# Two group-normalized self-attention layers with residuals over a batch of images

A Trainium2 kernel in raw Bass, and a series of changes to it. Each change is traced through the code, then its result is given.

A unit of the loop in `over_units` is one layer on one image: group normalization, projections, eight attention heads, output projection and residual; its normalization, values and first queries and keys are made in the prologue or while the unit before it runs. The operands of projections and scores are split into high and low `F32R` parts, and the listed fills alternate between the two `work` banks in the order of `unit_items`. The tensor engine fills PSUM, the scalar engine takes exponentials and the high parts of q, k and the head outputs, the vector engine takes statistics, maxima, low parts and normalization, the pool engine splits weights and shares the sums, and the sync engine issues the DMAs. Images pass between units through `state` in DRAM, with `resid` as a ring of three buffers. Order across engines comes from semaphores; inside the loop their thresholds are `Count` formulas in the unit number `u`.

## The inputs

The reference program's inputs, by name, type and shape:

~~~text
x: float32 [8, 512, 32, 32]
L0_conv_norm_w: float32 [512]
L0_conv_norm_b: float32 [512]
L0_conv_qkv_w: float32 [1536, 512]
L0_conv_qkv_b: float32 [1536]
L0_conv_proj_w: float32 [512, 512]
L0_conv_proj_b: float32 [512]
L1_conv_gn_w: float32 [512]
L1_conv_gn_b: float32 [512]
L1_conv_proj_w: float32 [1536, 512]
L1_conv_proj_b: float32 [1536]
L1_conv_out_w: float32 [512, 512]
L1_conv_out_b: float32 [512]
~~~

## The kernel

This version passes the check below.

~~~python
from contextlib import ExitStack
import concourse.bass as bass
import concourse.mybir as mybir
F32 = mybir.dt.float32
F32R = mybir.dt.float32r
ALU = mybir.AluOpType
ACT = mybir.ActivationFunctionType
AX = mybir.AxisListType
C, T = 512, 1024
HEADS, D = 8, 64
P = 128
KT = C // P
JT = T // P
NH = 512
HALVES = T // NH
PAIRS = HEADS // 2
GROUP = C // 32
EPS = 1e-5
SCALE = 1.0 / 8.0
GAMMA, BETA = 0, 4
AHEAD = 11
OWN = 17
BV, BO = 9, 13
STACK = [0, 2, 0, 1, 0, 2, 0, 1]
QK1, QK2, QK3, QK0, WV0, WV1, WO0, WO1 = range(8)
CHUNKS = 8
SLOT = [0, 1, 2, 0, 1, 2, 0, 1]
CHUNK_ROW = {QK0: 0, QK1: 1, QK2: 2, QK3: 3, WV0: 4, WV1: 5, WO0: 6, WO1: 7}
QK_CHUNK = [QK0, QK1, QK2, QK3]
PRO_CHUNKS = [QK0, WV0, WV1]
PRO = len(PRO_CHUNKS)
DRAINED_BY = {"q": "dve", "k": "dve", "max": "dve", "mrow": "act", "den": "act",
              "gm": "dve", "gv": "dve", "v": "act", "out": "dve"}
FOR_ACT, FOR_DVE = ("q", "k", "mrow", "den", "v"), ("max", "gm", "gv", "out")
def qk_items(pair):
    return [(kind, pair, n) for kind in "qk" for n in range(HALVES)]
def max_items(head):
    return [("max", head, i) for i in range(JT * HALVES)]
def spread(items, counts):
    out, at = [], 0
    for c in counts:
        out.append(items[at:at + c])
        at += c
    assert at == len(items)
    return out
STATS_AT = {(4, 4): 0, (4, 6): 1, (5, 6): 2, (6, 0): 3}
GROUP_AT = {(4, 5): [("gm", 0)], (4, 7): [("gv", 0), ("gm", 1)], (5, 1): [("gv", 1)],
            (5, 7): [("gm", 2)], (6, 1): [("gv", 2), ("gm", 3)], (6, 3): [("gv", 3)]}
APPLY_AT = {(5, 2): 0, (5, 3): 1, (6, 2): 2, (6, 4): 3}
RSTD_AT = {(4, 2): [0], (5, 0): [1], (6, 0): [2, 3]}
def unit_steps(last):
    steps = [[[] for _ in range(JT)] for _ in range(HEADS)]
    for h in range(HEADS):
        if h > 0:
            steps[h][1].append(("den", h - 1, 0))
        if last and h == HEADS - 1:
            continue
        if h % 2:
            qk = qk_items((h + 1) // 2)
            steps[h][0] += qk[:2]
            steps[h][1] += qk[2:]
            mx = spread(max_items(h + 1), [0, 0, 4, 3, 3, 3, 3, 0])
        else:
            mx = spread(max_items(h + 1), [3, 3, 2, 2, 2, 2, 2, 0])
        for j in range(JT):
            steps[h][j] += mx[j]
        steps[h][JT - 1] += [("mrow", h + 1, n) for n in range(HALVES)]
    if not last:
        for (h, j), group in GROUP_AT.items():
            steps[h][j] = [(kind, kt, 0) for kind, kt in group] + steps[h][j]
    return steps
def unit_tail(last):
    tail = [("den", HEADS - 1, 0)]
    if not last:
        tail += [("v", t, 0) for t in range(JT)]
    return tail + [("out", m, n) for m in range(KT) for n in range(HALVES)]
def unit_items(last):
    return [i for row in unit_steps(last) for step in row for i in step] + unit_tail(last)
def prologue_items():
    items = []
    for kt in range(KT):
        items += [("gm", kt, 0), ("gv", kt, 0)]
    items += qk_items(0) + [("v", t, 0) for t in range(JT)] + max_items(0) + [("mrow", 0, n) for n in range(HALVES)]
    return items
def drained(items, who):
    return sum(DRAINED_BY[k] == who for k, _, _ in items)
def per_unit(items, kinds):
    return sum(k in kinds for k, _, _ in items)
class Count:
    def __init__(self, first, each):
        self.first, self.each = first, each
    def after(self, u, n):
        return u * self.each + (self.first + n)
def build(nc, x, weights, params, state, units, images):
    loop_items, pro_items = unit_items(False), prologue_items()
    assert len(loop_items) % 2 == 0 and len(pro_items) % 2 == 0
    DRAINED = {who: Count(drained(pro_items, who), drained(loop_items, who)) for who in ("dve", "act")}
    FILLED = {who: Count(per_unit(pro_items, kinds), per_unit(loop_items, kinds))
              for who, kinds in (("act", FOR_ACT), ("dve", FOR_DVE))}
    QKS = Count(4, 16)
    STEPS = Count(0, HEADS * JT)
    ADDS = Count(0, 3 * HEADS)
    HEADC = Count(0, HEADS)
    MAXC = Count(1, HEADS)
    MROWS = Count(2, 2 * HEADS)
    CHUNKC = Count(PRO, CHUNKS)
    GN = Count(KT, KT)
    RESIDS = [Count(0, 16 * len(range(b, KT * HALVES, 3))) for b in range(3)]
    STORES = [Count(16 * len(range(b, images, 3)), RESIDS[b].each) for b in range(3)]
    assert images >= 3
    ctx = ExitStack()
    def sb(name, shape, dt=F32):
        return ctx.enter_context(nc.sbuf_tensor(name, shape, dt))
    def pb(name, shape):
        return ctx.enter_context(nc.psum_tensor(name, shape, F32))
    def sem(name):
        return ctx.enter_context(nc.semaphore(name))
    with ctx:
        x_tile = [sb(f"x_tile{i}", [P, T]) for i in range(2)]
        h_hi = sb("h_hi", [P, KT, T], F32R)
        h_lo = sb("h_lo", [P, KT, T], F32R)
        v_sb = sb("v_sb", [P, JT, C])
        w_stage = [sb(f"w_stage{i}", [P, 1024]) for i in range(2)]
        w_hi = sb("w_hi", [P, 3, 1024], F32R)
        w_lo = sb("w_lo", [P, 3, 1024], F32R)
        q_hh = [sb(f"q_hh{i}", [P, T], F32R) for i in range(3)]
        q_lm = [sb(f"q_lm{i}", [D + 1, T], F32R) for i in range(3)]
        k_hl = [sb(f"k_hl{i}", [P, T], F32R) for i in range(3)]
        k_h1 = [sb(f"k_h1{i}", [D + 1, T], F32R) for i in range(3)]
        probs = [sb(f"probs{i}", [P, T]) for i in range(4)]
        sum_dve = sb("sum_dve", [P, T])
        sum_pool = sb("sum_pool", [P, T])
        dens = sb("dens", [P, NH])
        o_nat = sb("o_nat", [P, T])
        o_hi = sb("o_hi", [P, PAIRS, T], F32R)
        o_lo = sb("o_lo", [P, PAIRS, T], F32R)
        resid = [sb(f"resid{i}", [P, NH]) for i in range(3)]
        ahead = sb("ahead", [P, AHEAD])
        own = sb("own", [P, OWN])
        ident = sb("ident", [P, P])
        ident_r = sb("ident_r", [P, P], F32R)
        group_avg = sb("group_avg", [P, P])
        ones = sb("ones", [P, D])
        mx = sb("mx", [P, JT, HALVES])
        mcol = sb("mcol", [P, JT], F32R)
        stats = sb("stats", [P, HALVES, 6])
        meanvar = sb("meanvar", [P, 2])
        gmean = [sb(f"gmean{i}", [P, 1]) for i in range(2)]
        spread_sq = sb("spread_sq", [P, 1])
        veps = [sb(f"veps{i}", [P, 1]) for i in range(2)]
        rstd = [sb(f"rstd{i}", [P, 1]) for i in range(2)]
        gain = sb("gain", [P, 1])
        minus_half = sb("minus_half", [P, 1])
        pace = sb("pace", [P, 1])
        pool_pace = sb("pool_pace", [P, 1])
        s_ps = [pb(f"s_ps{i}", [P, T]) for i in range(2)]
        work = [pb(f"work{i}", [P, NH]) for i in range(2)]
        o_ps = [pb(f"o_ps{i}", [P, NH]) for i in range(2)]
        x_loaded = [sem(f"x_loaded{i}") for i in range(2)]
        w_loaded = [sem(f"w_loaded{i}") for i in range(2)]
        resid_loaded = [sem(f"resid_loaded{i}") for i in range(3)]
        ahead_loaded = sem("ahead_loaded")
        own_loaded = sem("own_loaded")
        stored = [sem(f"stored{i}") for i in range(3)]
        filled = {"act": sem("filled_for_act"), "dve": sem("filled_for_dve")}
        scores_made = sem("scores_made")
        values_used = sem("values_used")
        act_drained = sem("act_drained")
        hi_made = sem("hi_made")
        exps_done = sem("exps_done")
        o_hi_made = sem("o_hi_made")
        dve_drained = sem("dve_drained")
        gn_scaled = sem("gn_scaled")
        h_hi_made = sem("h_hi_made")
        consts_dve = sem("consts_dve")
        adds_dve = sem("adds_dve")
        maxima_made = sem("maxima_made")
        recips_made = sem("recips_made")
        o_normed = sem("o_normed")
        o_lo_made = sem("o_lo_made")
        mx_parts = sem("mx_parts")
        stats_parts = sem("stats_parts")
        spread_steps = sem("spread_steps")
        gains_made = sem("gains_made")
        stats_made = sem("stats_made")
        spread_made = sem("spread_made")
        h_made = sem("h_made")
        consts_pool = sem("consts_pool")
        masks = sem("masks")
        adds_pool = sem("adds_pool")
        w_hi_made = sem("w_hi_made")
        w_split = sem("w_split")
        rstd_made = sem("rstd_made")
        block = ctx.enter_context(nc.Block())
        def w_tiles(chunk):
            n = 2 if chunk in (WV0, WV1) else 4
            return (w_hi[:, SLOT[chunk], :].rearrange("p (k c) -> p k c", k=n),
                    w_lo[:, SLOT[chunk], :].rearrange("p (k c) -> p k c", k=n))
        def qk_params(kind, pair):
            if pair == 0:
                return ahead, 8 + (kind == "k")
            return own, 3 * (pair - 1) + (kind == "k")
        def over_units(eng, body):
            if units > 1:
                with eng.Fori(0, units - 1) as u:
                    body(u, False)
            body(units - 1, True)
        @block.sync
        def _(sp):
            def load_chunk(n, nth, row, first):
                if not first:
                    sp.wait_ge(w_split, nth)
                sp.dma_start(w_stage[n][:, :], row).then_inc(w_loaded[n], 16)
            sp.dma_start(ahead[:, :], params[0, :, 0:AHEAD]).then_inc(ahead_loaded, 16)
            for kt in range(2):
                sp.dma_start(x_tile[kt][:, :], x[0, kt * P:(kt + 1) * P, :]).then_inc(x_loaded[kt], 16)
            for n in range(2):
                load_chunk((n + 1) % 2, n, weights[0, CHUNK_ROW[PRO_CHUNKS[n]]], True)
            for kt in range(2, KT):
                sp.wait_ge(h_made, kt - 1)
                sp.dma_start(x_tile[kt % 2][:, :], x[0, kt * P:(kt + 1) * P, :]).then_inc(x_loaded[kt % 2], 16)
            load_chunk(1, 1, weights[0, CHUNK_ROW[PRO_CHUNKS[2]]], False)
            for b in range(images):
                sp.dma_start(state[b], x[b]).then_inc(stored[b % 3], 16)
            def unit(u, last):
                def held(value):
                    return value if isinstance(value, int) else sp.snap(value)
                layer, here, made = held(u // images), held(u + 0), held(u + images)
                if not last:
                    after, nxt = held((u + 1) // images), held(u + 1)
                items = unit_items(last)
                splits = [held(CHUNKC.after(u, i - 1)) for i in range(CHUNKS if not last else QK3 + 3)]
                gn_done = [held(GN.after(u, k)) for k in range(3)] if not last else []
                outs = [held(DRAINED["dve"].after(u, drained(items[:items.index(("out", m, n)) + 1], "dve")))
                        for m in range(KT) for n in range(HALVES)]
                stores = [held(STORES[i % 3].after(u, 16 * (i // 3 + 1))) for i in range(KT * HALVES)]
                earlier = [held(STORES[b].after(u, 0)) for b in range(3)]
                def chunk(i):
                    of = after if i in (QK0, WV0, WV1) else layer
                    load_chunk(i % 2, splits[i], weights[of, CHUNK_ROW[i]], False)
                def x_load(kt):
                    sp.dma_start(x_tile[kt % 2][:, :], state[nxt, kt * P:(kt + 1) * P, :]).then_inc(x_loaded[kt % 2], 16)
                def rows(m, n):
                    return (slice(m * P, (m + 1) * P), slice(n * NH, (n + 1) * NH))
                chunk(QK1)
                sp.dma_start(own[:, :], params[layer, :, AHEAD:]).then_inc(own_loaded, 16)
                chunk(QK2)
                chunk(QK3)
                if not last:
                    chunk(QK0)
                    for b in range(3):
                        sp.wait_ge(stored[b], earlier[b])
                    sp.dma_start(ahead[:, :], params[after, :, 0:AHEAD]).then_inc(ahead_loaded, 16)
                    sp.wait_ge(h_made, gn_done[0])
                    x_load(0)
                    x_load(1)
                    chunk(WV0)
                    chunk(WV1)
                    sp.wait_ge(h_made, gn_done[1])
                    x_load(2)
                    sp.wait_ge(h_made, gn_done[2])
                    x_load(3)
                    chunk(WO0)
                    chunk(WO1)
                else:
                    for n, i in enumerate((WO0, WO1)):
                        sp.wait_ge(w_split, splits[QK3 + 1 + n])
                        sp.dma_start(w_stage[(QK3 + 1 + n) % 2][:, :], weights[layer, CHUNK_ROW[i]]).then_inc(
                            w_loaded[(QK3 + 1 + n) % 2], 16)
                def load(i):
                    if i >= 3:
                        sp.wait_ge(stored[i % 3], stores[i - 3])
                    r, c = rows(*divmod(i, HALVES))
                    sp.dma_start(resid[i % 3][:, :], state[here, r, c]).then_inc(resid_loaded[i % 3], 16)
                if last:
                    for b in range(3):
                        sp.wait_ge(stored[b], earlier[b])
                load(0)
                load(1)
                for i in range(KT * HALVES):
                    if i + 2 < KT * HALVES:
                        load(i + 2)
                    r, c = rows(*divmod(i, HALVES))
                    sp.wait_ge(dve_drained, outs[i])
                    sp.dma_start(state[made, r, c], resid[i % 3][:, :]).then_inc(stored[i % 3], 16)
                if last:
                    for i in range(KT * HALVES - 3, KT * HALVES):
                        sp.wait_ge(stored[i % 3], stores[i])
            over_units(sp, unit)
        @block.gpsimd
        def _(pool):
            nc.gpsimd.memset(ident[:, :], 0.0).then_inc(masks, 1)
            nc.gpsimd.memset(group_avg[:, :], 1.0 / GROUP).then_inc(masks, 1)
            nc.gpsimd.memset(ones[:, :], 1.0).then_inc(consts_pool, 1)
            nc.gpsimd.memset(minus_half[:, :], -0.5).then_inc(consts_pool, 1)
            pool.wait_ge(masks, 2)
            nc.gpsimd.affine_select(out=ident[:, :], in_=ident[:, :], compare_op=ALU.not_equal, fill=1.0,
                                    base=0, pattern=[[-1, P]], channel_multiplier=1).then_inc(consts_pool, 1)
            by_group = group_avg[:, :].rearrange("p (g c) -> p g c", c=GROUP)
            nc.gpsimd.affine_select(out=by_group, in_=by_group, compare_op=ALU.is_ge, fill=0.0, base=0,
                                    pattern=[[-GROUP, P // GROUP], [0, GROUP]], channel_multiplier=1).then_inc(masks, 1)
            pool.wait_ge(masks, 3)
            nc.gpsimd.affine_select(out=by_group, in_=by_group, compare_op=ALU.is_ge, fill=0.0, base=GROUP - 1,
                                    pattern=[[GROUP, P // GROUP], [0, GROUP]], channel_multiplier=-1).then_inc(consts_pool, 1)
            pool.wait_ge(consts_pool, 4)
            def split(chunk, stage, nth, loads):
                pool.wait_ge(w_loaded[stage], loads)
                nc.gpsimd.tensor_tensor(pool_pace[:, :], minus_half[:, :], minus_half[:, :], ALU.add)
                nc.gpsimd.tensor_copy(w_hi[:, SLOT[chunk], :], w_stage[stage][:, :]).then_inc(w_hi_made, 1)
                pool.wait_ge(w_hi_made, nth + 1)
                nc.gpsimd.tensor_tensor(w_lo[:, SLOT[chunk], :], w_stage[stage][:, :],
                                        w_hi[:, SLOT[chunk], :].bitcast(F32), ALU.subtract).then_inc(w_split, 1)
            def rstd_of(kt, drained_to):
                pool.wait_ge(dve_drained, drained_to)
                nc.gpsimd.tensor_tensor(rstd[kt % 2][:, :], veps[kt % 2][:, :], minus_half[:, :], ALU.pow).then_inc(rstd_made, 1)
            split(QK0, 1, 0, 16)
            split(WV0, 0, 1, 16)
            for kt in range(KT):
                rstd_of(kt, drained(pro_items[:pro_items.index(("gv", kt, 0)) + 1], "dve"))
            split(WV1, 1, 2, 32)
            def unit(u, last):
                items = unit_items(last)
                def split_here(i, place=None):
                    place = i if place is None else place
                    stage = place % 2
                    loads = Count(16 * (1 + stage), 64).after(u, 16 * (place // 2 + 1))
                    if i in (QK1, QK2, QK3):
                        pool.wait_ge(filled["act"], FILLED["act"].after(u, 0))
                        pool.wait_ge(filled["dve"], FILLED["dve"].after(u, 0))
                    else:
                        user = {QK0: ("k", 1, 1), WV0: ("k", 2, 1), WV1: ("k", 3, 1),
                                WO0: ("k", 1 if last else 4, 1), WO1: ("k", 2, 1) if last else ("v", JT - 1, 0)}[i]
                        upto = items[:items.index(user) + 1]
                        pool.wait_ge(filled["act"], FILLED["act"].after(u, per_unit(upto, FOR_ACT)))
                    split(i, stage, CHUNKC.after(u, place), loads)
                def add(h, k):
                    j = 2 * k + 3
                    if k == 0 and h > 0:
                        upto = items[:items.index(("den", h - 1, 0)) + 1]
                        pool.wait_ge(filled["act"], FILLED["act"].after(u, per_unit(upto, FOR_ACT)))
                    if k > 0:
                        pool.wait_ge(adds_pool, ADDS.after(u, 3 * h + k))
                    pool.wait_ge(exps_done, STEPS.after(u, h * JT + j + 1))
                    first = probs[1] if k == 0 else sum_pool
                    nc.gpsimd.tensor_tensor(sum_pool[:, :], first[:, :], probs[j % 4][:, :], ALU.add).then_inc(adds_pool, 1)
                before = {0: QK1, 1: QK2, 2: QK3}
                if not last:
                    before.update({3: QK0, 4: WV0, 6: WV1})
                for h in range(HEADS):
                    if h in before:
                        split_here(before[h])
                    for k in range(3):
                        if not last:
                            for kt in RSTD_AT.get((h, k), []):
                                upto = items[:items.index(("gv", kt, 0)) + 1]
                                rstd_of(kt, DRAINED["dve"].after(u, drained(upto, "dve")))
                        add(h, k)
                if not last:
                    split_here(WO0)
                    split_here(WO1)
                else:
                    split_here(WO0, QK3 + 1)
                    split_here(WO1, QK3 + 2)
            over_units(pool, unit)
        @block.scalar
        def _(act):
            def filled_of(kinds_items, item):
                upto = kinds_items[:kinds_items.index(item) + 1]
                return per_unit(upto, FOR_ACT)
            def qk_hi(item, bank, heads, col, par):
                kind, _, n = item
                for half, s in enumerate(heads):
                    rows = slice(half * D, (half + 1) * D)
                    src, bias = work[bank][rows, :], par[rows, col:col + 1]
                    cols = slice(n * NH, (n + 1) * NH)
                    if kind == "q":
                        outs = (q_hh[s][0:D, cols], q_hh[s][D:P, cols])
                    else:
                        outs = (k_hl[s][0:D, cols], k_h1[s][0:D, cols])
                    for k, out in enumerate(outs):
                        done = nc.scalar.activation(out, src, ACT.Identity, bias=bias)
                        if half == 1 and k == 1:
                            done.then_inc(hi_made, 1)
            def mrow(item, bank, s):
                n = item[2]
                nc.scalar.activation(q_lm[s][D:D + 1, n * NH:(n + 1) * NH], work[bank][0:1, :], ACT.Copy,
                                     scale=-1.0).then_inc(act_drained, 1)
            def take(items, item, at):
                kind, a, n = item
                bank = items.index(item) % 2
                act.wait_ge(filled["act"], at(filled_of(items, item)))
                if kind in "qk":
                    pair = a % PAIRS
                    par, col = qk_params(kind, pair)
                    qk_hi(item, bank, (STACK[2 * pair], STACK[2 * pair + 1]), col, par)
                elif kind == "mrow":
                    mrow(item, bank, STACK[a % HEADS])
                elif kind == "den":
                    nc.scalar.copy(dens[:, :], work[bank][:, :]).then_inc(act_drained, 1)
                else:
                    nc.scalar.copy(v_sb[:, a, :], work[bank][:, :]).then_inc(act_drained, 1)
            act.wait_ge(ahead_loaded, 16)
            for item in pro_items:
                if item[0] in FOR_ACT:
                    take(pro_items, item, lambda n: n)
            def unit(u, last):
                items, steps = unit_items(last), unit_steps(last)
                def at(n):
                    return FILLED["act"].after(u, n)
                def o_high(h):
                    rows = slice(h % 2 * D, (h % 2 + 1) * D)
                    act.wait_ge(o_normed, HEADC.after(u, h + 1))
                    nc.scalar.activation(o_hi[rows, h // 2, :], o_nat[rows, :], ACT.Identity,
                                         bias=own[rows, BV + h // 2:BV + h // 2 + 1]).then_inc(o_hi_made, 1)
                def exp(h, j):
                    act.wait_ge(scores_made, STEPS.after(u, h * JT + j + 1))
                    if h > 0 or j >= 4:
                        act.wait_ge(values_used, STEPS.after(u, h * JT + j - 3))
                        mine = adds_pool if j % 2 else adds_dve
                        need = {4: 3 * h + 1, 5: 3 * h + 1, 0: 3 * h - 1, 1: 3 * h - 1, 2: 3 * h, 3: 3 * h}.get(j)
                        if need is not None:
                            act.wait_ge(mine, ADDS.after(u, need))
                    nc.scalar.activation(probs[j % 4][:, :], s_ps[j % 2][:, :], ACT.Exp, scale=SCALE).then_inc(exps_done, 1)
                for h in range(HEADS):
                    if h == 1:
                        act.wait_ge(own_loaded, Count(0, 16).after(u, 16))
                    if h == HEADS - 1 and not last:
                        act.wait_ge(ahead_loaded, Count(16, 16).after(u, 16))
                    for j in range(JT):
                        if j < JT - 1:
                            exp(h, j)
                        for item in steps[h][j]:
                            if item[0] in ("q", "k", "mrow", "den"):
                                take(items, item, at)
                        if j == JT - 1:
                            exp(h, j)
                        if j == 7 and h > 0:
                            o_high(h - 1)
                for item in unit_tail(last):
                    if item[0] in ("den", "v"):
                        take(items, item, at)
                    if item == ("v", 1, 0):
                        o_high(HEADS - 1)
                if last:
                    o_high(HEADS - 1)
            over_units(act, unit)
        @block.vector
        def _(dve):
            v = nc.vector
            def filled_of(items, item):
                upto = items[:items.index(item) + 1]
                return per_unit(upto, FOR_DVE)
            def qks_of(items, item):
                upto = items[:items.index(item) + 1]
                return per_unit(upto, ("q", "k"))
            def qk_lo(item, bank, heads, col, par):
                kind, _, n = item
                cols = slice(n * NH, (n + 1) * NH)
                for half, s in enumerate(heads):
                    rows = slice(half * D, (half + 1) * D)
                    src = work[bank][rows, :]
                    if kind == "q":
                        hi, bias, out = q_hh[s][rows, cols], par[rows, col:col + 1], q_lm[s][0:D, cols]
                    else:
                        hi, bias, out = k_hl[s][0:D, cols], par[0:D, col + half:col + half + 1], k_hl[s][D:P, cols]
                    done = v.scalar_tensor_tensor(out=out, in0=src, scalar=bias, in1=hi.bitcast(F32),
                                                  op0=ALU.add, op1=ALU.subtract)
                done.then_inc(dve_drained, 1)
            def gn_stats(kt, nth_load, nth):
                dve.wait_ge(x_loaded[kt % 2], nth_load)
                for n in range(HALVES):
                    v.bn_stats(stats[:, n, :], x_tile[kt % 2][:, n * NH:(n + 1) * NH]).then_inc(stats_parts, 1)
                dve.wait_ge(stats_parts, 2 * nth + 2)
                v.memset(pace[:, :], 0.0)
                v.bn_aggr(meanvar[:, :], stats[:, :, :]).then_inc(stats_made, 1)
            def gn_mean(kt, bank, nth):
                v.tensor_tensor(spread_sq[:, :], meanvar[:, 0:1], work[bank][:, 0:1], ALU.subtract).then_inc(spread_steps, 1)
                v.tensor_copy(gmean[kt % 2][:, :], work[bank][:, 0:1]).then_inc(dve_drained, 1)
                dve.wait_ge(spread_steps, 2 * nth + 1)
                v.tensor_tensor(spread_sq[:, :], spread_sq[:, :], spread_sq[:, :], ALU.mult).then_inc(spread_steps, 1)
                dve.wait_ge(spread_steps, 2 * nth + 2)
                v.tensor_tensor(spread_sq[:, :], spread_sq[:, :], meanvar[:, 1:2], ALU.add).then_inc(spread_made, 1)
            def gn_var(kt, bank):
                done = v.tensor_scalar(veps[kt % 2][:, :], work[bank][:, 0:1], EPS, None, ALU.add)
                done.then_inc(dve_drained, 1)
            def gn_apply(kt, nth):
                dve.wait_ge(rstd_made, nth + 1)
                v.tensor_tensor(gain[:, :], rstd[kt % 2][:, :], ahead[:, GAMMA + kt:GAMMA + kt + 1], ALU.mult).then_inc(gains_made, 1)
                dve.wait_ge(gains_made, nth + 1)
                v.tensor_scalar(x_tile[kt % 2][:, :], x_tile[kt % 2][:, :], gmean[kt % 2][:, :], gain[:, :],
                                ALU.subtract, ALU.mult).then_inc(gn_scaled, 1)
                beta = ahead[:, BETA + kt:BETA + kt + 1]
                dve.wait_ge(gn_scaled, nth + 1)
                v.tensor_scalar(h_hi[:, kt, :], x_tile[kt % 2][:, :], beta, None, ALU.add).then_inc(h_hi_made, 1)
                dve.wait_ge(h_hi_made, nth + 1)
                v.scalar_tensor_tensor(out=h_lo[:, kt, :], in0=x_tile[kt % 2][:, :], scalar=beta,
                                       in1=h_hi[:, kt, :].bitcast(F32), op0=ALU.add, op1=ALU.subtract).then_inc(h_made, 1)
            def maximum(item, bank, nth_head):
                t, n = divmod(item[2], HALVES)
                ins = v.reduce_max(mx[:, t, n:n + 1], work[bank][:, :], axis=AX.X)
                ins.then_inc(dve_drained, 1)
            def maxima(drained_to, nth):
                dve.wait_ge(dve_drained, drained_to)
                v.tensor_tensor(mcol[:, :], mx[:, :, 0], mx[:, :, 1], ALU.max).then_inc(maxima_made, 1)
            def take(items, item, at, u):
                kind, a, n = item
                bank = items.index(item) % 2
                upto = drained(items[:items.index(item) + 1], "dve")
                if kind in "qk":
                    pair = a % PAIRS
                    par, col = qk_params(kind, pair)
                    dve.wait_ge(hi_made, at("qk", qks_of(items, item)))
                    qk_lo(item, bank, (STACK[2 * pair], STACK[2 * pair + 1]), col, par)
                    return
                dve.wait_ge(filled["dve"], at("filled", filled_of(items, item)))
                if kind == "max":
                    maximum(item, bank, None)
                    if n == JT * HALVES - 1:
                        maxima(at("drained", upto), None)
                elif kind == "gm":
                    gn_mean(a, bank, at("gn", a))
                elif kind == "gv":
                    gn_var(a, bank)
                elif kind == "out":
                    i = a * HALVES + n
                    dve.wait_ge(resid_loaded[i % 3], RESIDS[i % 3].after(u, 16 * (i // 3 + 1)))
                    done = v.scalar_tensor_tensor(out=resid[i % 3][:, :], in0=work[bank][:, :],
                                                  scalar=own[:, BO + a:BO + a + 1], in1=resid[i % 3][:, :],
                                                  op0=ALU.add, op1=ALU.add)
                    done.then_inc(dve_drained, 1)
            def before_loop(what, n):
                return n
            for s in range(3):
                v.memset(k_h1[s][D:D + 1, :].bitcast(F32), 1.0).then_inc(consts_dve, 1)
            dve.wait_ge(consts_pool, 4)
            v.tensor_copy(ident_r[:, :], ident[:, :]).then_inc(consts_dve, 1)
            dve.wait_ge(ahead_loaded, 16)
            for kt in range(KT):
                gn_stats(kt, 16 * (kt // 2 + 1), kt)
                take(pro_items, ("gm", kt, 0), before_loop, 0)
                take(pro_items, ("gv", kt, 0), before_loop, 0)
                gn_apply(kt, kt)
            for item in pro_items:
                if item[0] in ("q", "k", "max"):
                    take(pro_items, item, before_loop, 0)
            def unit(u, last):
                items, steps = unit_items(last), unit_steps(last)
                def at(what, n):
                    return {"qk": QKS, "filled": FILLED["dve"], "drained": DRAINED["dve"], "gn": GN}[what].after(u, n)
                def add(h, k):
                    j = 2 * k + 2
                    if k > 0:
                        dve.wait_ge(adds_dve, ADDS.after(u, 3 * h + k))
                    dve.wait_ge(exps_done, STEPS.after(u, h * JT + j + 1))
                    first = probs[0] if k == 0 else sum_dve
                    v.tensor_tensor(sum_dve[:, :], first[:, :], probs[j % 4][:, :], ALU.add).then_inc(adds_dve, 1)
                def reciprocal(h, piece):
                    if piece == 0:
                        upto = items[:items.index(("den", h, 0)) + 1]
                        dve.wait_ge(act_drained, DRAINED["act"].after(u, drained(upto, "act")))
                    cols = slice(piece * P, (piece + 1) * P)
                    v.reciprocal(dens[:, cols], dens[:, cols]).then_inc(recips_made, 1)
                def normalize(h):
                    dve.wait_ge(recips_made, Count(0, 4 * HEADS).after(u, 4 * h + 4))
                    for half in range(HALVES):
                        rows = slice(half * D, (half + 1) * D)
                        done = v.tensor_tensor(o_nat[h % 2 * D:(h % 2 + 1) * D, half * NH:(half + 1) * NH],
                                               o_ps[h % 2][rows, :], dens[rows, :], ALU.mult)
                    done.then_inc(o_normed, 1)
                def o_low(h):
                    rows = slice(h % 2 * D, (h % 2 + 1) * D)
                    dve.wait_ge(o_hi_made, HEADC.after(u, h + 1))
                    v.scalar_tensor_tensor(out=o_lo[rows, h // 2, :], in0=o_nat[rows, :],
                                           scalar=own[rows, BV + h // 2:BV + h // 2 + 1],
                                           in1=o_hi[rows, h // 2, :].bitcast(F32),
                                           op0=ALU.add, op1=ALU.subtract).then_inc(o_lo_made, 1)
                for h in range(HEADS):
                    if h == 1:
                        dve.wait_ge(own_loaded, Count(0, 16).after(u, 16))
                    if h == 5 and not last:
                        dve.wait_ge(ahead_loaded, Count(16, 16).after(u, 16))
                    for j in range(JT):
                        if not last and (h, j) in STATS_AT:
                            kt = STATS_AT[h, j]
                            gn_stats(kt, Count(32, 32).after(u, 16 * (kt // 2 + 1)), GN.after(u, kt))
                        for item in steps[h][j]:
                            if DRAINED_BY[item[0]] == "dve":
                                take(items, item, at, u)
                        if not last and (h, j) in APPLY_AT:
                            kt = APPLY_AT[h, j]
                            gn_apply(kt, GN.after(u, kt))
                        if j in (3, 5, 7):
                            add(h, (j - 3) // 2)
                        if h > 0 and 2 <= j <= 5:
                            reciprocal(h - 1, j - 2)
                        if h > 0 and j == 6:
                            normalize(h - 1)
                        if h > 1 and j == 0:
                            o_low(h - 2)
                o_low(HEADS - 2)
                for piece in range(4):
                    reciprocal(HEADS - 1, piece)
                normalize(HEADS - 1)
                o_low(HEADS - 1)
                for item in unit_tail(last):
                    if item[0] == "out":
                        take(items, item, at, u)
            over_units(dve, unit)
        @block.tensor
        def _(pe):
            mm = nc.tensor.matmul
            def three(out, w, x, k, n, flip=False):
                (wh, wl), (xh, xl) = w, x
                pairs = [(xh, wh), (xh, wl), (xl, wh)] if flip else [(wh, xh), (wl, xh), (wh, xl)]
                for i, (a, b) in enumerate(pairs):
                    last = mm(out, a, b, start=(k == 0 and i == 0), stop=(k == n - 1 and i == 2))
                return last
            def fill(items, item, prior, u):
                kind, a, n = item
                pos = items.index(item)
                bank = work[pos % 2]
                if pos < 2:
                    if prior is not None:
                        pe.wait_ge(dve_drained, prior("dve", 0))
                        pe.wait_ge(act_drained, prior("act", 0))
                else:
                    who = DRAINED_BY[items[pos - 2][0]]
                    upto = drained(items[:pos - 1], who)
                    pe.wait_ge(dve_drained if who == "dve" else act_drained, upto if prior is None else prior(who, upto))
                if kind in "qk":
                    wh, wl = w_tiles(QK_CHUNK[a % PAIRS])
                    cols = slice(0, P) if kind == "q" else slice(P, 2 * P)
                    for k in range(KT):
                        last = three(bank[:, :], (wh[:, k, cols], wl[:, k, cols]),
                                     (h_hi[:, k, n * NH:(n + 1) * NH], h_lo[:, k, n * NH:(n + 1) * NH]), k, KT)
                    last.then_inc(filled["act"], 1)
                elif kind == "max":
                    s = STACK[a % HEADS]
                    t, half = divmod(n, HALVES)
                    mm(bank[:, :], q_hh[s][0:D, t * P:(t + 1) * P], k_hl[s][0:D, half * NH:(half + 1) * NH],
                       start=True, stop=True).then_inc(filled["dve"], 1)
                elif kind == "mrow":
                    for t in range(JT // HALVES):
                        last = mm(bank[0:1, t * P:(t + 1) * P], mcol[:, n * 4 + t:n * 4 + t + 1], ident_r[:, :],
                                  start=True, stop=True)
                    last.then_inc(filled["act"], 1)
                elif kind == "den":
                    for half in range(HALVES):
                        out, cols = bank[half * D:(half + 1) * D, :], slice(half * NH, (half + 1) * NH)
                        mm(out, ones[:, :], sum_dve[:, cols], start=True, stop=False)
                        last = mm(out, ones[:, :], sum_pool[:, cols], start=False, stop=True)
                    last.then_inc(filled["act"], 1)
                elif kind == "gm":
                    mm(bank[:, 0:1], group_avg[:, :], meanvar[:, 0:1], start=True, stop=True).then_inc(filled["dve"], 1)
                elif kind == "gv":
                    mm(bank[:, 0:1], group_avg[:, :], spread_sq[:, :], start=True, stop=True).then_inc(filled["dve"], 1)
                elif kind == "v":
                    for k in range(KT):
                        wh, wl = w_tiles(WV0 if k < 2 else WV1)
                        tok = slice(a * P, (a + 1) * P)
                        last = three(bank[:, :], (wh[:, k % 2, :], wl[:, k % 2, :]),
                                     (h_hi[:, k, tok], h_lo[:, k, tok]), k, KT, flip=True)
                    last.then_inc(filled["act"], 1)
                elif kind == "out":
                    wh, wl = w_tiles(WO0 if a < 2 else WO1)
                    cols = slice(a % 2 * P, (a % 2 + 1) * P)
                    for k in range(KT):
                        half = slice(n * NH, (n + 1) * NH)
                        last = three(bank[:, :], (wh[:, k, cols], wl[:, k, cols]), (o_hi[:, k, half], o_lo[:, k, half]), k, KT)
                    last.then_inc(filled["dve"], 1)
            pe.wait_ge(consts_pool, 4)
            pe.wait_ge(consts_dve, 4)
            for item in pro_items:
                kind, a, n = item
                if kind == "gm":
                    pe.wait_ge(stats_made, a + 1)
                elif kind == "gv":
                    pe.wait_ge(spread_made, a + 1)
                elif kind == "q" and n == 0:
                    pe.wait_ge(h_made, KT)
                    pe.wait_ge(w_split, PRO)
                elif kind == "max" and n == 0:
                    pe.wait_ge(dve_drained, drained(pro_items[:pro_items.index(item)], "dve"))
                elif kind == "mrow" and n == 0:
                    pe.wait_ge(maxima_made, 1)
                fill(pro_items, item, None, 0)
            def unit(u, last):
                items, steps = unit_items(last), unit_steps(last)
                def prior(who, n):
                    return DRAINED[who].after(u, n)
                def scores(h, j):
                    g, s = h * JT + j, STACK[h]
                    if j >= 2 or h > 0:
                        pe.wait_ge(exps_done, STEPS.after(u, g - 1))
                    if j == 0:
                        at = prologue_or(items, h)
                        pe.wait_ge(act_drained, DRAINED["act"].after(u, at))
                    keys = slice(j * P, (j + 1) * P)
                    for n in range(HALVES):
                        half = slice(n * NH, (n + 1) * NH)
                        mm(s_ps[j % 2][:, half], k_hl[s][:, keys], q_hh[s][:, half], start=True, stop=False)
                    for n in range(HALVES):
                        half = slice(n * NH, (n + 1) * NH)
                        done = mm(s_ps[j % 2][:, half], k_h1[s][:, keys], q_lm[s][:, half], start=False, stop=True)
                    done.then_inc(scores_made, 1)
                def values(h, j):
                    pe.wait_ge(exps_done, STEPS.after(u, h * JT + j + 1))
                    if j == 0 and h >= 2:
                        pe.wait_ge(o_normed, HEADC.after(u, h - 1))
                    for half in range(HALVES):
                        done = mm(o_ps[h % 2][half * D:(half + 1) * D, :], v_sb[:, j, h * D:(h + 1) * D],
                                  probs[j % 4][:, half * NH:(half + 1) * NH], start=(j == 0), stop=(j == JT - 1))
                    done.then_inc(values_used, 1)
                def ready(item):
                    kind, a, n = item
                    if kind == "gm":
                        pe.wait_ge(stats_made, GN.after(u, a + 1))
                    elif kind == "gv":
                        pe.wait_ge(spread_made, GN.after(u, a + 1))
                    elif kind == "q" and n == 0:
                        chunk = QK_CHUNK[a % PAIRS]
                        pe.wait_ge(w_split, CHUNKC.after(u, chunk + 1))
                        if a == PAIRS:
                            pe.wait_ge(h_made, GN.after(u, KT))
                    elif kind == "max" and n == 0 and a % 2 == 0:
                        upto = items[:items.index(("k", a // 2, HALVES - 1)) + 1]
                        pe.wait_ge(dve_drained, DRAINED["dve"].after(u, drained(upto, "dve")))
                    elif kind == "mrow" and n == 0:
                        pe.wait_ge(maxima_made, MAXC.after(u, a))
                    elif kind == "den":
                        pe.wait_ge(adds_dve, ADDS.after(u, 3 * a + 3))
                        pe.wait_ge(adds_pool, ADDS.after(u, 3 * a + 3))
                    elif kind == "v" and a == 0:
                        pe.wait_ge(w_split, CHUNKC.after(u, WV1 + 1))
                    elif kind == "out" and n == 0 and a % 2 == 0:
                        if a == 0:
                            pe.wait_ge(o_lo_made, HEADC.after(u, HEADS))
                        place = (WO0 if a == 0 else WO1) if not last else QK3 + 1 + a // 2
                        pe.wait_ge(w_split, CHUNKC.after(u, place + 1))
                for h in range(HEADS):
                    for j in range(JT):
                        rows = steps[h][j]
                        if j == JT - 1:
                            for item in rows:
                                ready(item)
                                fill(items, item, prior, u)
                        scores(h, j)
                        if j > 0:
                            values(h, j - 1)
                        elif h > 0:
                            values(h - 1, JT - 1)
                        if j < JT - 1:
                            for item in rows:
                                ready(item)
                                fill(items, item, prior, u)
                values(HEADS - 1, JT - 1)
                for item in unit_tail(last):
                    ready(item)
                    fill(items, item, prior, u)
            def prologue_or(items, h):
                if h == 0:
                    return 0
                return drained(items[:items.index(("mrow", h, HALVES - 1)) + 1], "act")
            over_units(pe, unit)
_WEIGHTS = ("L0_conv_qkv_w", "L0_conv_proj_w", "L1_conv_proj_w", "L1_conv_out_w")
def lay_out(inputs):
    import numpy as np
    def f(name):
        return np.asarray(inputs[name])
    w1 = f("L1_conv_proj_w").reshape(HEADS, 3, D, C).transpose(1, 0, 2, 3).reshape(3 * C, C)
    b1 = f("L1_conv_proj_b").reshape(HEADS, 3, D).transpose(1, 0, 2).reshape(3 * C)
    layers = [
        (f("L0_conv_norm_w"), f("L0_conv_norm_b"), f("L0_conv_qkv_w"), f("L0_conv_qkv_b"), f("L0_conv_proj_w"), f("L0_conv_proj_b")),
        (f("L1_conv_gn_w"), f("L1_conv_gn_b"), w1, b1, f("L1_conv_out_w"), f("L1_conv_out_b")),
    ]
    weights = np.zeros((2, 8, P, 1024), np.float32)
    params = np.zeros((2, P, AHEAD + OWN), np.float32)
    for n, (gamma, beta, wqkv, bqkv, wo, bo) in enumerate(layers):
        wt = wqkv.T.reshape(KT, P, 3, C)
        for p in range(PAIRS):
            qk = wt[:, :, 0:2, p * P:(p + 1) * P]
            weights[n, p] = qk.transpose(1, 0, 2, 3).reshape(P, 1024)
        for i in range(2):
            weights[n, 4 + i] = wt[2 * i:2 * i + 2, :, 2, :].transpose(1, 0, 2).reshape(P, 1024)
            weights[n, 6 + i] = wo.T.reshape(KT, P, 2, 256)[:, :, i].transpose(1, 0, 2).reshape(P, 1024)
        bq, bk, bv = bqkv.reshape(3, PAIRS, P)
        params[n, :, GAMMA:GAMMA + KT] = gamma.reshape(KT, P).T
        params[n, :, BETA:BETA + KT] = beta.reshape(KT, P).T
        for p in range(PAIRS):
            at = 8 if p == 0 else AHEAD + 3 * (p - 1)
            params[n, :, at] = bq[p]
            params[n, :, at + 1] = bk[p]
            params[n, :D, at + 2] = bk[p, D:]
            params[n, D:, at + 2] = bk[p, :D]
        params[n, :, AHEAD + BV:AHEAD + BV + PAIRS] = bv.T
        params[n, :, AHEAD + BO:AHEAD + BO + KT] = bo.reshape(KT, P).T
    return weights, params
def kernel(**inputs):
    import numpy as np
    import concourse.bacc as bacc
    from concourse.bass_utils import run_bass_kernel_spmd as run
    x = np.asarray(inputs["x"])
    images = x.shape[0]
    weights, params = lay_out(inputs)
    arrays = {"x": x.reshape(images, C, T), "weights": weights, "params": params}
    nc = bacc.Bacc("TRN2", target_bir_lowering=False, num_devices=1)
    args = [nc.dram_tensor(n, a.shape, F32, kind="ExternalInput").ap() for n, a in arrays.items()]
    state = nc.dram_tensor("state", (3 * images, C, T), F32, kind="ExternalOutput").ap()
    build(nc, *args, state, 2 * images, images)
    r = run(nc, [arrays], core_ids=[0])
    return r.results[0]["state"][2 * images:].reshape(x.shape)
~~~

## The check

Each version is built for the chip and then run in the instruction-level simulator with its race detector on. The run must end, and the outputs must be finite and agree with the reference within bounds. A version can fail by a data race (a PSUM bank conflict among them), a semaphore race, a deadlock, NaN or inf, wrong values, a read of memory that it has not written, or a refusal by the build. The simulator fills memory that was never written with NaN and refuses most reads of bytes that still belong to an earlier tile.

## Change 1, to the kernel above

~~~diff
--- before.py
+++ after.py
@@ -29,9 +29,9 @@
 QK_CHUNK = [QK0, QK1, QK2, QK3]
 PRO_CHUNKS = [QK0, WV0, WV1]
 PRO = len(PRO_CHUNKS)
-DRAINED_BY = {"q": "dve", "k": "dve", "max": "dve", "mrow": "act", "den": "act",
+DRAINED_BY = {"q": "dve", "k": "dve", "max": "dve", "mrow": "act", "den": "dve",
               "gm": "dve", "gv": "dve", "v": "act", "out": "dve"}
-FOR_ACT, FOR_DVE = ("q", "k", "mrow", "den", "v"), ("max", "gm", "gv", "out")
+FOR_ACT, FOR_DVE = ("q", "k", "mrow", "v"), ("max", "den", "gm", "gv", "out")
 def qk_items(pair):
     return [(kind, pair, n) for kind in "qk" for n in range(HALVES)]
 def max_items(head):
@@ -130,7 +130,7 @@
         probs = [sb(f"probs{i}", [P, T]) for i in range(4)]
         sum_dve = sb("sum_dve", [P, T])
         sum_pool = sb("sum_pool", [P, T])
-        dens = sb("dens", [P, NH])
+        recip = sb("recip", [P, NH])
         o_nat = sb("o_nat", [P, T])
         o_hi = sb("o_hi", [P, PAIRS, T], F32R)
         o_lo = sb("o_lo", [P, PAIRS, T], F32R)
@@ -337,7 +337,7 @@
                     j = 2 * k + 3
                     if k == 0 and h > 0:
                         upto = items[:items.index(("den", h - 1, 0)) + 1]
-                        pool.wait_ge(filled["act"], FILLED["act"].after(u, per_unit(upto, FOR_ACT)))
+                        pool.wait_ge(filled["dve"], FILLED["dve"].after(u, per_unit(upto, FOR_DVE)))
                     if k > 0:
                         pool.wait_ge(adds_pool, ADDS.after(u, 3 * h + k))
                     pool.wait_ge(exps_done, STEPS.after(u, h * JT + j + 1))
@@ -395,8 +395,6 @@
                     qk_hi(item, bank, (STACK[2 * pair], STACK[2 * pair + 1]), col, par)
                 elif kind == "mrow":
                     mrow(item, bank, STACK[a % HEADS])
-                elif kind == "den":
-                    nc.scalar.copy(dens[:, :], work[bank][:, :]).then_inc(act_drained, 1)
                 else:
                     nc.scalar.copy(v_sb[:, a, :], work[bank][:, :]).then_inc(act_drained, 1)
             act.wait_ge(ahead_loaded, 16)
@@ -430,19 +428,16 @@
                         if j < JT - 1:
                             exp(h, j)
                         for item in steps[h][j]:
-                            if item[0] in ("q", "k", "mrow", "den"):
+                            if item[0] in ("q", "k", "mrow"):
                                 take(items, item, at)
                         if j == JT - 1:
                             exp(h, j)
-                        if j == 7 and h > 0:
+                        if j == 2 and h > 0:
                             o_high(h - 1)
+                o_high(HEADS - 1)
                 for item in unit_tail(last):
-                    if item[0] in ("den", "v"):
+                    if item[0] == "v":
                         take(items, item, at)
-                    if item == ("v", 1, 0):
-                        o_high(HEADS - 1)
-                if last:
-                    o_high(HEADS - 1)
             over_units(act, unit)
         @block.vector
         def _(dve):
@@ -521,6 +516,15 @@
                     gn_mean(a, bank, at("gn", a))
                 elif kind == "gv":
                     gn_var(a, bank)
+                elif kind == "den":
+                    h = a
+                    v.reciprocal(recip[:, :], work[bank][:, :]).then_inc(dve_drained, 1)
+                    dve.wait_ge(dve_drained, at("drained", upto))
+                    for half in range(HALVES):
+                        rows = slice(half * D, (half + 1) * D)
+                        done = v.tensor_tensor(o_nat[h % 2 * D:(h % 2 + 1) * D, half * NH:(half + 1) * NH],
+                                               o_ps[h % 2][rows, :], recip[rows, :], ALU.mult)
+                    done.then_inc(o_normed, 1)
                 elif kind == "out":
                     i = a * HALVES + n
                     dve.wait_ge(resid_loaded[i % 3], RESIDS[i % 3].after(u, 16 * (i // 3 + 1)))
@@ -554,19 +558,6 @@
                     dve.wait_ge(exps_done, STEPS.after(u, h * JT + j + 1))
                     first = probs[0] if k == 0 else sum_dve
                     v.tensor_tensor(sum_dve[:, :], first[:, :], probs[j % 4][:, :], ALU.add).then_inc(adds_dve, 1)
-                def reciprocal(h, piece):
-                    if piece == 0:
-                        upto = items[:items.index(("den", h, 0)) + 1]
-                        dve.wait_ge(act_drained, DRAINED["act"].after(u, drained(upto, "act")))
-                    cols = slice(piece * P, (piece + 1) * P)
-                    v.reciprocal(dens[:, cols], dens[:, cols]).then_inc(recips_made, 1)
-                def normalize(h):
-                    dve.wait_ge(recips_made, Count(0, 4 * HEADS).after(u, 4 * h + 4))
-                    for half in range(HALVES):
-                        rows = slice(half * D, (half + 1) * D)
-                        done = v.tensor_tensor(o_nat[h % 2 * D:(h % 2 + 1) * D, half * NH:(half + 1) * NH],
-                                               o_ps[h % 2][rows, :], dens[rows, :], ALU.mult)
-                    done.then_inc(o_normed, 1)
                 def o_low(h):
                     rows = slice(h % 2 * D, (h % 2 + 1) * D)
                     dve.wait_ge(o_hi_made, HEADC.after(u, h + 1))
@@ -591,16 +582,9 @@
                             gn_apply(kt, GN.after(u, kt))
                         if j in (3, 5, 7):
                             add(h, (j - 3) // 2)
-                        if h > 0 and 2 <= j <= 5:
-                            reciprocal(h - 1, j - 2)
-                        if h > 0 and j == 6:
-                            normalize(h - 1)
-                        if h > 1 and j == 0:
-                            o_low(h - 2)
-                o_low(HEADS - 2)
-                for piece in range(4):
-                    reciprocal(HEADS - 1, piece)
-                normalize(HEADS - 1)
+                        if j == 4 and h > 0:
+                            o_low(h - 1)
+                take(items, ("den", HEADS - 1, 0), at, u)
                 o_low(HEADS - 1)
                 for item in unit_tail(last):
                     if item[0] == "out":
@@ -649,7 +633,7 @@
                         out, cols = bank[half * D:(half + 1) * D, :], slice(half * NH, (half + 1) * NH)
                         mm(out, ones[:, :], sum_dve[:, cols], start=True, stop=False)
                         last = mm(out, ones[:, :], sum_pool[:, cols], start=False, stop=True)
-                    last.then_inc(filled["act"], 1)
+                    last.then_inc(filled["dve"], 1)
                 elif kind == "gm":
                     mm(bank[:, 0:1], group_avg[:, :], meanvar[:, 0:1], start=True, stop=True).then_inc(filled["dve"], 1)
                 elif kind == "gv":
~~~

The change moves the draining of `den` from the scalar engine to the vector engine, which takes the reciprocal straight from `work` into `recip` and normalizes at once, with `o_high` and `o_low` moved earlier. Two things are to be checked: whether every wait on `filled` and the drained semaphores still counts the item it guards, and whether `o_nat`, `o_ps` and `recip` are overwritten only after their last readers.

`den` now stands in `FOR_DVE`, and `DRAINED_BY` gives it `"dve"`. The tensor engine raises `filled["dve"]` for it, and its one `dve_drained` increment is on `v.reciprocal(recip[:, :], work[bank][:, :])`. The vector engine takes it at its list position: step 1 of the next head, or ahead of `out` for head 7. All thresholds on the `filled` and drained semaphores derive from those tables, so each counts its item, the pool engine's wait in `add` included. `o_high(h - 1)` closes no circle: that `den` fill needs exponentials only through `exp(h, 0)`.

`values(h, JT - 1)` precedes the `den` fill of head h, and the Trainium skill's page "PSUM — Partial Sum Buffer" says matmuls complete in program order, so the multiplies read a finished `o_ps`. Head h+2 overwrites that bank after `o_normed` reaches h+1; across units, `out` waits for eight `o_lo_made`. `recip` is read behind a `dve_drained` wait and rewritten only after `o_low(h)`, whose wait for `o_high(h)` follows the `o_normed` raised by head h's multiplies. `o_low(h)`, which waits for `o_high(h)`, runs in step 4 of head h+1, before head h+2's multiply rewrites those `o_nat` rows.

Verdict: it passes the check.

Result: the version passed the check.

## Change 2, on top of change 1

~~~diff
--- before.py
+++ after.py
@@ -106,8 +106,6 @@
     CHUNKC = Count(PRO, CHUNKS)
     GN = Count(KT, KT)
     RESIDS = [Count(0, 16 * len(range(b, KT * HALVES, 3))) for b in range(3)]
-    STORES = [Count(16 * len(range(b, images, 3)), RESIDS[b].each) for b in range(3)]
-    assert images >= 3
     ctx = ExitStack()
     def sb(name, shape, dt=F32):
         return ctx.enter_context(nc.sbuf_tensor(name, shape, dt))
@@ -162,6 +160,7 @@
         ahead_loaded = sem("ahead_loaded")
         own_loaded = sem("own_loaded")
         stored = [sem(f"stored{i}") for i in range(3)]
+        copied = sem("copied")
         filled = {"act": sem("filled_for_act"), "dve": sem("filled_for_dve")}
         scores_made = sem("scores_made")
         values_used = sem("values_used")
@@ -221,7 +220,7 @@
                 sp.dma_start(x_tile[kt % 2][:, :], x[0, kt * P:(kt + 1) * P, :]).then_inc(x_loaded[kt % 2], 16)
             load_chunk(1, 1, weights[0, CHUNK_ROW[PRO_CHUNKS[2]]], False)
             for b in range(images):
-                sp.dma_start(state[b], x[b]).then_inc(stored[b % 3], 16)
+                sp.dma_start(state[b], x[b]).then_inc(copied, 16)
             def unit(u, last):
                 def held(value):
                     return value if isinstance(value, int) else sp.snap(value)
@@ -233,8 +232,7 @@
                 gn_done = [held(GN.after(u, k)) for k in range(3)] if not last else []
                 outs = [held(DRAINED["dve"].after(u, drained(items[:items.index(("out", m, n)) + 1], "dve")))
                         for m in range(KT) for n in range(HALVES)]
-                stores = [held(STORES[i % 3].after(u, 16 * (i // 3 + 1))) for i in range(KT * HALVES)]
-                earlier = [held(STORES[b].after(u, 0)) for b in range(3)]
+                stores = [held(RESIDS[i % 3].after(u, 16 * (i // 3 + 1))) for i in range(KT * HALVES)]
                 def chunk(i):
                     of = after if i in (QK0, WV0, WV1) else layer
                     load_chunk(i % 2, splits[i], weights[of, CHUNK_ROW[i]], False)
@@ -248,8 +246,7 @@
                 chunk(QK3)
                 if not last:
                     chunk(QK0)
-                    for b in range(3):
-                        sp.wait_ge(stored[b], earlier[b])
+                    sp.wait_ge(copied, 16 * images)
                     sp.dma_start(ahead[:, :], params[after, :, 0:AHEAD]).then_inc(ahead_loaded, 16)
                     sp.wait_ge(h_made, gn_done[0])
                     x_load(0)
@@ -272,9 +269,6 @@
                         sp.wait_ge(stored[i % 3], stores[i - 3])
                     r, c = rows(*divmod(i, HALVES))
                     sp.dma_start(resid[i % 3][:, :], state[here, r, c]).then_inc(resid_loaded[i % 3], 16)
-                if last:
-                    for b in range(3):
-                        sp.wait_ge(stored[b], earlier[b])
                 load(0)
                 load(1)
                 for i in range(KT * HALVES):
@@ -283,9 +277,8 @@
                     r, c = rows(*divmod(i, HALVES))
                     sp.wait_ge(dve_drained, outs[i])
                     sp.dma_start(state[made, r, c], resid[i % 3][:, :]).then_inc(stored[i % 3], 16)
-                if last:
-                    for i in range(KT * HALVES - 3, KT * HALVES):
-                        sp.wait_ge(stored[i % 3], stores[i])
+                for i in range(KT * HALVES - 3, KT * HALVES):
+                    sp.wait_ge(stored[i % 3], stores[i])
             over_units(sp, unit)
         @block.gpsimd
         def _(pool):
@@ -779,17 +772,22 @@
         params[n, :, AHEAD + BV:AHEAD + BV + PAIRS] = bv.T
         params[n, :, AHEAD + BO:AHEAD + BO + KT] = bo.reshape(KT, P).T
     return weights, params
+def make(images, layers=2):
+    import concourse.bacc as bacc
+    units = images * layers
+    nc = bacc.Bacc("TRN2", target_bir_lowering=False, num_devices=1)
+    x = nc.dram_tensor("x", (images, C, T), F32, kind="ExternalInput").ap()
+    w = nc.dram_tensor("weights", (2, 8, P, 1024), F32, kind="ExternalInput").ap()
+    p = nc.dram_tensor("params", (2, P, AHEAD + OWN), F32, kind="ExternalInput").ap()
+    state = nc.dram_tensor("state", (units + images, C, T), F32, kind="ExternalOutput").ap()
+    build(nc, x, w, p, state, units, images)
+    return nc
 def kernel(**inputs):
     import numpy as np
-    import concourse.bacc as bacc
     from concourse.bass_utils import run_bass_kernel_spmd as run
     x = np.asarray(inputs["x"])
     images = x.shape[0]
     weights, params = lay_out(inputs)
-    arrays = {"x": x.reshape(images, C, T), "weights": weights, "params": params}
-    nc = bacc.Bacc("TRN2", target_bir_lowering=False, num_devices=1)
-    args = [nc.dram_tensor(n, a.shape, F32, kind="ExternalInput").ap() for n, a in arrays.items()]
-    state = nc.dram_tensor("state", (3 * images, C, T), F32, kind="ExternalOutput").ap()
-    build(nc, *args, state, 2 * images, images)
-    r = run(nc, [arrays], core_ids=[0])
+    nc = make(images)
+    r = run(nc, [{"x": x.reshape(images, C, T), "weights": weights, "params": params}], core_ids=[0])
     return r.results[0]["state"][2 * images:].reshape(x.shape)
~~~

The change counts the copies of `x` into `state` on a new semaphore `copied`, ends every unit with waits on `stored`, drops the `earlier` waits, and moves construction into `make`. Two things are to be checked: whether every `load` from `state[here]` follows the copy that fills it, in the last unit too, and whether each reuse of `resid` across units follows the store that reads it.

The prologue issues `images` copies, each adding 16 to `copied`, so `16 * images` is reached only when all have landed. Every unit that is not last waits for it on the sync engine ahead of `x_load` and `load`. The last unit has no such wait, but `units = images * layers` with `layers=2`, so earlier units have passed it. Moreover its `here` is `2 * images - 1`, a row block written by the stores of unit `images - 1`, not by a copy.

Stores 0 to 7 of a unit fall on `stored[i % 3]` as three, three and two, which is 48, 48 and 32 increments. The closing loop covers `i` of 5, 6 and 7, whose `stores` values are `32u + 32`, `48u + 48` and `48u + 48`: every store so far. The next unit therefore starts with no store in flight, and `load(0)` to `load(2)` overwrite free buffers. The version it starts from asserts `images >= 3` and passes, so `state[nxt]` too was stored in an earlier, closed unit.

Verdict: it passes the check.

Result: the version passed the check.

## Change 3, on top of change 2

~~~diff
--- before.py
+++ after.py
@@ -106,6 +106,8 @@
     CHUNKC = Count(PRO, CHUNKS)
     GN = Count(KT, KT)
     RESIDS = [Count(0, 16 * len(range(b, KT * HALVES, 3))) for b in range(3)]
+    STORES = [Count(16 * len(range(b, images, 3)), RESIDS[b].each) for b in range(3)]
+    assert images >= 3
     ctx = ExitStack()
     def sb(name, shape, dt=F32):
         return ctx.enter_context(nc.sbuf_tensor(name, shape, dt))
@@ -160,7 +162,6 @@
         ahead_loaded = sem("ahead_loaded")
         own_loaded = sem("own_loaded")
         stored = [sem(f"stored{i}") for i in range(3)]
-        copied = sem("copied")
         filled = {"act": sem("filled_for_act"), "dve": sem("filled_for_dve")}
         scores_made = sem("scores_made")
         values_used = sem("values_used")
@@ -220,7 +221,7 @@
                 sp.dma_start(x_tile[kt % 2][:, :], x[0, kt * P:(kt + 1) * P, :]).then_inc(x_loaded[kt % 2], 16)
             load_chunk(1, 1, weights[0, CHUNK_ROW[PRO_CHUNKS[2]]], False)
             for b in range(images):
-                sp.dma_start(state[b], x[b]).then_inc(copied, 16)
+                sp.dma_start(state[b], x[b]).then_inc(stored[b % 3], 16)
             def unit(u, last):
                 def held(value):
                     return value if isinstance(value, int) else sp.snap(value)
@@ -232,7 +233,8 @@
                 gn_done = [held(GN.after(u, k)) for k in range(3)] if not last else []
                 outs = [held(DRAINED["dve"].after(u, drained(items[:items.index(("out", m, n)) + 1], "dve")))
                         for m in range(KT) for n in range(HALVES)]
-                stores = [held(RESIDS[i % 3].after(u, 16 * (i // 3 + 1))) for i in range(KT * HALVES)]
+                stores = [held(STORES[i % 3].after(u, 16 * (i // 3 + 1))) for i in range(KT * HALVES)]
+                earlier = [held(STORES[b].after(u, 0)) for b in range(3)]
                 def chunk(i):
                     of = after if i in (QK0, WV0, WV1) else layer
                     load_chunk(i % 2, splits[i], weights[of, CHUNK_ROW[i]], False)
@@ -246,7 +248,8 @@
                 chunk(QK3)
                 if not last:
                     chunk(QK0)
-                    sp.wait_ge(copied, 16 * images)
+                    for b in range(3):
+                        sp.wait_ge(stored[b], earlier[b])
                     sp.dma_start(ahead[:, :], params[after, :, 0:AHEAD]).then_inc(ahead_loaded, 16)
                     sp.wait_ge(h_made, gn_done[0])
                     x_load(0)
@@ -277,8 +280,9 @@
                     r, c = rows(*divmod(i, HALVES))
                     sp.wait_ge(dve_drained, outs[i])
                     sp.dma_start(state[made, r, c], resid[i % 3][:, :]).then_inc(stored[i % 3], 16)
-                for i in range(KT * HALVES - 3, KT * HALVES):
-                    sp.wait_ge(stored[i % 3], stores[i])
+                if last:
+                    for i in range(KT * HALVES - 3, KT * HALVES):
+                        sp.wait_ge(stored[i % 3], stores[i])
             over_units(sp, unit)
         @block.gpsimd
         def _(pool):
~~~

The change puts the copies of `x` back on `stored`, restores `STORES` and the `earlier` waits of units that are not last, and limits the closing `stored` waits to the last unit. Two things are to be checked: whether the first three calls of `load` in the last unit follow the previous unit's stores from `resid`, and whether the `STORES` totals count every copy and store on each semaphore.

The last unit issues `load(0)` to `load(2)` with no wait on `stored`. The previous unit's stores 6, 7 and 5 read those buffers, and its SP stream then goes on to `chunk(QK1)`. Stores and chunk loads all span 128 partitions, so each runs on all 16 DMA engines. The Trainium skill's page "DMA: Bandwidth & Descriptors" states that a semaphore increment lands only after every earlier write from that engine.

So when `w_loaded[0]` reaches `64u + 32`, the stores have landed. The pool engine waits for that before splitting QK1 and raising `w_split` to `8u + 4`. `chunk(QK3)` waits for `splits[QK3]`, the same `8u + 4`, and precedes `load(0)`. The buffers are free.

`stored[b]` receives 16 for each of `len(range(b, images, 3))` copies, the `first` of `STORES`, and 48, 48 or 32 per unit, its `each`. `earlier` thus equals everything issued before unit `u`. Rows of the last `here` came from unit `units - 1 - images`, inside the totals awaited in unit `units - 2` because `images >= 3`.

Verdict: it passes the check.

Result: the version passed the check.

## Change 4, on top of change 2

~~~diff
--- before.py
+++ after.py
@@ -264,6 +264,7 @@
                         sp.wait_ge(w_split, splits[QK3 + 1 + n])
                         sp.dma_start(w_stage[(QK3 + 1 + n) % 2][:, :], weights[layer, CHUNK_ROW[i]]).then_inc(
                             w_loaded[(QK3 + 1 + n) % 2], 16)
+                sp.wait_ge(copied, 16 * images)
                 def load(i):
                     if i >= 3:
                         sp.wait_ge(stored[i % 3], stores[i - 3])
~~~

The change adds a wait for `copied` to reach `16 * images` before the `resid` loads of every unit, the last included. Two things are to be checked: whether all copies that increment `copied` are issued ahead of this wait so that it can be met in every unit, and whether every `load` from `state[here]` is ordered after the write of those rows for any number of units.

`for b in range(images)` in the prologue of the sync engine issues every copy with `.then_inc(copied, 16)`, before `over_units(sp, unit)` enters the first unit. None of those copies waits for anything a unit produces. The semaphore therefore climbs to exactly `16 * images`, nothing lowers it, and the new wait can be met in every unit. The count is the full total, so reaching it means that every copy has landed.

`load` reads `state[here]` with `here` equal to `u`. For `u` below `images` the rows are a copy's, and the new wait stands between the copies and `load(0)` in each unit, also when the first unit is the last. For `u` from `images` on, the rows were stored in unit `u - images`, which ended with waits for `stores[5]`, `stores[6]` and `stores[7]`: 32, 48 and 48 increments per unit on the three semaphores, all its stores. Those same waits free all three `resid` buffers before the next unit's `load(0)`.

Verdict: it passes the check.

Result: the version passed the check.

## Change 5, on top of change 2

~~~diff
--- before.py
+++ after.py
@@ -264,6 +264,7 @@
                         sp.wait_ge(w_split, splits[QK3 + 1 + n])
                         sp.dma_start(w_stage[(QK3 + 1 + n) % 2][:, :], weights[layer, CHUNK_ROW[i]]).then_inc(
                             w_loaded[(QK3 + 1 + n) % 2], 16)
+                sp.wait_ge(copied, 16 * images)
                 def load(i):
                     if i >= 3:
                         sp.wait_ge(stored[i % 3], stores[i - 3])
@@ -277,8 +278,9 @@
                     r, c = rows(*divmod(i, HALVES))
                     sp.wait_ge(dve_drained, outs[i])
                     sp.dma_start(state[made, r, c], resid[i % 3][:, :]).then_inc(stored[i % 3], 16)
-                for i in range(KT * HALVES - 3, KT * HALVES):
-                    sp.wait_ge(stored[i % 3], stores[i])
+                if last:
+                    for i in range(KT * HALVES - 3, KT * HALVES):
+                        sp.wait_ge(stored[i % 3], stores[i])
             over_units(sp, unit)
         @block.gpsimd
         def _(pool):
~~~

The change adds a wait on `copied` before the `resid` loads of every unit and keeps the closing waits on `stored` for the last unit only. Two things are to be checked: whether the first three calls of `load` in a unit follow the previous unit's stores from the same `resid` buffers, and whether reads of `state` by `x_load` and `load` follow the stores that wrote those rows.

A unit that is not last now ends with stores 5, 6 and 7 possibly in flight from `resid[2]`, `resid[0]` and `resid[1]`. The next unit queues `chunk(QK1)` behind them. These DMAs span 128 partitions and use all 16 engines, and the Trainium skill's page "DMA: Bandwidth & Descriptors" has each semaphore increment land only after every earlier write from its engine. When `w_loaded[0]` reaches `64u + 32`, the stores have therefore landed. The pool engine waits for that count, splits QK1 and raises `w_split` to `8u + 4`, which `chunk(QK3)` awaits. `load(0)`, `load(1)` and `load(2)` come later in that stream.

`x_load` reads `state[nxt]` and `load` reads `state[here]`. Rows below `images` are copies, and a wait for the full `16 * images` precedes both. Other rows were stored in units `u + 1 - images` and `u - images`. The kernel printed above passes with `assert images >= 3`, so both units precede `u`, and `chunk(QK3)`, ahead of either read, implies their stores have landed.

Verdict: it passes the check.

Result: the version passed the check.
